# Two-layer graph network with weighted max and sum edge aggregation

A Trainium2 kernel in raw Bass, and a series of changes to it. Each change is traced through the code, then its result is given.

Each of the 128 partitions walks 1,563 edges in two phases, a running maximum in phase 0 and a running sum in phase 1. For a step, the row comes from G (filled by indirect gathers on the GPSIMD queue), from XR, or from one-hot matmuls; the scalar engine scales it by the edge weight into PSUM, and the vector engine's `combine` folds it into S, three slots of 16 steps that the sync engine stores to `scan1` or `scan2`. The tensor engine does the projections, transposes, degree histogram and one-hot products, and `fix_runs` and `node_rows` then join runs across partitions and gather one row per node. U and CP are reused: XR rows of U, once read, give way to LO1, SE, HOT and ROWS. Explicit semaphores order the engines against one another: s_g for gathers, s_mul for scaled rows, s_cmb for combined steps and s_sst for stores.

## The inputs

The reference program's inputs, by name, type and shape:

~~~text
x: float32 [12500, 128]
src: int32 [200000]
dst: int32 [200000]
edge_attr_128: float32 [200000, 128]
edge_weight: float32 [200000]
L0_gnn_W_pool: float32 [128, 128]
L0_gnn_b_pool: float32 [128]
L0_gnn_W1_self: float32 [128, 128]
L0_gnn_W1_neigh: float32 [128, 128]
L0_gnn_b1: float32 [128]
L0_gnn_W2_self: float32 [128, 128]
L0_gnn_W2_neigh: float32 [128, 128]
L0_gnn_b2: float32 [128]
~~~

## The kernel

This version passes the check below. Parts that the changes do not touch are left out, as marked.

~~~python
from contextlib import ExitStack
import concourse.bass as bass
from concourse import mybir
P = 128
D = 128
N = 12500
E = 200000
NT = 98
NP = NT * P
TS = 1563
EP = TS * P
T = 16
NB = (TS + T - 1) // T
GT = 4
NGR = (NT + GT - 1) // GT
NG = 16
NX = 16
NS = 3
RW = D + 1
NRS = 3
K = 88
LOADS = [1, 1, 2, 4, 5, 6, 6]
NGX = NGR + K // GT
XAT = {128 + 6 * i: i for i in range(K)}
SEQ = [t for t in range(TS) if t not in XAT]
NJ = NT // 2
SPL = 40
SPL1 = 160
Q1 = [(0, 568 + 64 * i, 64) for i in range(15)]
Q2 = [(1, SPL + 59 * i, 59) for i in range(25)]
QUADS = Q1 + Q2
QN = len(QUADS)
K1 = len(Q1) * NJ
NHOT = 4
def quad_steps(u):
    phase, t, n = QUADS[u]
    t = (t + n + 25) // 4 * 4
    while t % 16 == 8 or phase == 0 and any(t + i in XAT for i in range(4)):
        t += 4
    return range(t, t + 4)
def quad_mul(u):
    return QUADS[u][0] * TS + quad_steps(u)[-1] + 1
PICKS = {(phase, t + j * n // NJ): [] for phase, t, n in QUADS for j in range(NJ)}
for u, (phase, t, n) in enumerate(QUADS):
    for j in range(NJ):
        PICKS[phase, t + j * n // NJ].append((u, j))
SOURCES = {(phase, max(t // T - 3, 0)): u for u, (phase, t, n) in enumerate(QUADS)}
TAKEN = {(phase, t + n + 7): u for u, (phase, t, n) in enumerate(QUADS)}
READ = {(phase, t + n + 11): u for u, (phase, t, n) in enumerate(QUADS)}
SPLIT = [(g, k) for r in range(0, NGR, 2) for k in range(3) for g in range(r, min(r + 2, NGR))]
SPLIT_STEPS = [{n: SPL1 + 4 * n for n in range(len(SPLIT))}, {n: n // 2 for n in range(len(SPLIT))}]
SPLIT_PLACES = [{t: [n for n in places if places[n] == t] for t in places.values()} for places in SPLIT_STEPS]
assert max(SPLIT_PLACES[1]) < SPL
SCALAR_LAG = 6
PAT = {(QUADS[u][0], t): (u, i) for u in range(QN) for i, t in enumerate(quad_steps(u))}
GORD = [(0, t) for t in SEQ if (0, t) not in PAT] + [(1, t) for t in range(TS) if (1, t) not in PAT]
SLOT = {pt: n for n, pt in enumerate(GORD)}
AT = {t: n for n, t in enumerate(SEQ)}
H0 = 3
HE = 92
HS = 34
def slot_of(phase, t):
    return SLOT.get((phase, t))
def column(t):
    return XAT[t] if t in XAT else K + AT[t]
NEG = -1.0e38
TINY = 1e-12
ALU = mybir.AluOpType
ACT = mybir.ActivationFunctionType
# ... lines 70 to 72 left out
TWO = 0x40000000
U8 = mybir.dt.uint8
def tiles_of(g):
    if g >= NGR:
        return range(NGR * GT + (g - NGR) * GT, NGR * GT + (g - NGR + 1) * GT)
    return range(g * GT, min(g * GT + GT, NT))
def steps_of(b):
    return range(b * T, min(b * T + T, TS))
def hist_of(b):
    early = 2 * (HS - H0)
    if b < HS:
        return [k for k in (2 * (b - H0), 2 * (b - H0) + 1) if k >= 0]
    return [k for k in range(early, NB) if HS + (k - early) * (HE - HS) // (NB - early) == b]
AHEAD = 16
OWN_FIRST, OWN_EACH = 120, 57
OWN = {OWN_FIRST + OWN_EACH * g: g for g in range(NGR + 1)}
assert max(OWN) + AHEAD < TS and OWN_FIRST > len(SPLIT) + AHEAD
def own_groups(b):
    return [g for g in range(3 * b, 3 * b + 3) if 0 <= g < NGR]
def own_load_block(g):
    return (OWN_FIRST + OWN_EACH * g - AHEAD) // T - 2
def own_store_block(g):
    return (OWN_FIRST + OWN_EACH * (g + 1)) // T + 1
def build(nc, x, src, srcq, dstx, ew, w_pool, b_pool, w1s, w1n, b1, w2s, w2n, b2, out):
    feat = nc.dram_tensor("feat_tab", (NP, D), F32).ap()
    htab = nc.dram_tensor("h_tab", (NP, D), F32).ap()
    scan1 = nc.dram_tensor("scan1", (EP, RW), F32).ap()
    scan2 = nc.dram_tensor("scan2", (EP, D), F32).ap()
    own1tab = nc.dram_tensor("own1_tab", (NP, D), F32).ap()
    owntab = nc.dram_tensor("own_tab", (NP, D), F32).ap()
    codes = nc.dram_tensor("codes", (QN, 8 * P), BF16).ap()
    with ExitStack() as ctx:
        def sb(name, shape, dt=F32):
            return ctx.enter_context(nc.sbuf_tensor(name, shape, dt))
        def ps(name, shape, dt=F32):
            return ctx.enter_context(nc.psum_tensor(name, shape, dt))
        def sem(name):
            return ctx.enter_context(nc.semaphore(name))
        A = sb("A", [P, NT, D])
        AB = A[:, :, :].rearrange("p n d -> p (n d)").bitcast(BF16).rearrange("p (n k d) -> p n k d", k=2, d=D)
        G = sb("G", [P, NG, D])
        S = sb("S", [P, NS, T, RW])
        S2 = S[:, :, :, :].rearrange("p n t d -> p n (t d)")[:, :, 0:T * D].rearrange("p n (t d) -> p n t d", d=D)
        SR = (S, S2)
        TMP = S[:, NS - 1, :, :].rearrange("p t d -> p (t d)")[:, 0:TS]
        SRC = sb("SRC", [P, TS], I32)
        nh, nl = T * NT, T * P
        CP = sb("CP", [P, nh + nl])
        CUR = CP[:, 0:TS].bitcast(I32)
        PRV = CP[:, nh:nh + TS].bitcast(I32)
        HI = CP[:, 0:nh].bitcast(BF16).rearrange("p (k n t) -> p k n t", k=4, t=8)
        LO = CP[:, nh:nh + nl].bitcast(BF16).rearrange("p (k n t) -> p k n t", k=4, t=8)
        EW = sb("EW", [P, TS])
        M = sb("M", [P, TS])
        C = sb("C", [P, TS])
        WS = sb("WS", [P, TS])
        HL = sb("HL", [P, TS + 1])
        HB = HL[:, :].bitcast(BF16)[:, 0:TS]
        LB = HL[:, :].bitcast(BF16)[:, TS + 1:2 * TS + 1]
        U = sb("U", [P, K * D])
        XR = U[:, :].rearrange("p (k d) -> p k d", d=D)
        LO1 = U[:, 0:NT * P // 2].bitcast(BF16).rearrange("p (n d) -> p n d", d=D)
        PB = (U[:, NT * P // 2:NT * P // 2 + 28 * P], CP[:, 0:28 * P])
        SE = [v[:, 0:8 * P].rearrange("p (k n) -> p k n", k=2) for v in PB]
        HOT = [v[:, 8 * P:24 * P].bitcast(BF16).rearrange("p (k n) -> p k n", k=NHOT) for v in PB]
        ROWS = [v[:, 24 * P:28 * P] for v in PB]
        at = [0]
        def part(*shape):
            n = 1
            for k in shape:
                n *= k
            at[0] += n
            assert at[0] <= K * D
            v = U[:, at[0] - n:at[0]]
            return v.rearrange("p (a b c) -> p a b c", b=shape[1], c=shape[2])
        NR = part(NRS, GT, RW)
        NTT = part(2, GT, P)
        RST = part(3, GT, D)
        X = part(3, GT, D)
        LU = (K * D - at[0]) // (GT * P // 2) * GT
        LOU = U[:, at[0]:at[0] + LU * P // 2].bitcast(BF16).rearrange("p (n d) -> p n d", d=D)
        LOH = HL[:, 0:(NT - LU) * P // 2].bitcast(BF16).rearrange("p (n d) -> p n d", d=D)
        BB = sb("BB", [P, D])
# ... lines 156 to 158 left out
        QX = first[:, 0:8 * P]
        QB = first[:, 8 * P:12 * P].bitcast(BF16)
        F = sb("F", [P, 3, GT, D])
        FR = sb("FR", [P, RW])
        CX = sb("CX", [P, P + 1])
        W = sb("W", [P, 5, D])
        BO = [sb(f"BO{i}", [P, D]) for i in range(2)]
# ... lines 166 to 181 left out
        iot = scr[:, :].bitcast(I32)
        eps5 = sb("eps5", [P, 1])
        neg = sb("neg", [P, 1])
        st6 = sb("st6", [P, 2, GT, 6])
# ... lines 186 to 225 left out
        s_fst = [sem(f"s_fst{i}") for i in range(3)]
        s_v = sem("s_v")
        s_dg = sem("s_dg")
        s_bc = sem("s_bc")
        s_q = sem("s_q")
        s_g = [sem(f"s_g{i}") for i in range(NG)]
        s_xg = [sem(f"s_xg{i}") for i in range(NX)]
        s_mul = sem("s_mul")
        s_cmb = sem("s_cmb")
        s_wc = sem("s_wc")
        s_ws = sem("s_ws")
# ... lines 237 to 241 left out
        s_hist = sem("s_hist")
        s_hc = sem("s_hc")
        s_cum = sem("s_cum")
        s_e = sem("s_e")
# ... lines 246 to 250 left out
        s_fg = sem("s_fg")
        s_ff = sem("s_ff")
        s_fs = sem("s_fs")
        s_n = [sem(f"s_n{i}") for i in range(NRS * GT)]
        s_sc = sem("s_sc")
        s_mt = sem("s_mt")
        s_nt = sem("s_nt")
        s_mm = sem("s_mm")
        s_rst = sem("s_rst")
        s_ssq = sem("s_ssq")
        s_nsq = sem("s_nsq")
        s_rn = sem("s_rn")
        s_hn = sem("s_hn")
        s_hst = [sem(f"s_hst{i}") for i in range(3)]
        s_qt = sem("s_qt")
        s_qh = sem("s_qh")
        s_qp = sem("s_qp")
        s_qc = sem("s_qc")
        s_x2 = [sem(f"s_xx{i}") for i in range(3)]
# ... lines 270 to 283 left out
        def rows(tab, g):
            n = len(tiles_of(g))
            return tab[g * GT * P:(g * GT + n) * P, :].rearrange("(j p) d -> p j d", p=P)
        def uses(slot, n, of):
            return len(range(slot, of, n))
        def all_done(eng, sems, of, times=1):
            for i, s in enumerate(sems):
                eng.wait_ge(s, 16 * uses(i, len(sems), of) * times)
        def arrived(eng, sems, i, of=0, times=1):
            n = len(sems)
            eng.wait_ge(sems[i % n], 16 * (times * uses(i % n, n, of) + i // n + 1))
        iota2 = pC[:, :].bitcast(BF16).rearrange("p (n t) -> p n t", t=8)
        def bank(g):
            return g % 2 if g < NGR else 0
        def low_tile(phase, j):
            if phase == 0:
                return LO1[:, j, :]
            return LOU[:, j, :] if j < LU else LOH[:, j - LU, :]
        def third(phase, g, k):
            r = tiles_of(g)
            a, c = r[0], r[-1] + 1
            if k < 2:
                return AB[:, a:c, k, :]
            if phase == 0:
                return LO1[:, a:c, :]
            return LOU[:, a:c, :] if c <= LU else LOH[:, a - LU:c - LU, :]
        def split_done(eng, phase, g, k):
            before = phase * 3 * len(range(g % 2, NGR, 2))
            eng.wait_ge(s_sd[g % 2], before + 3 * (g // 2) + k + 1)
        def scaled(t):
            return (pT, pM)[t // 4 % 2][1][:, t % 4, :]
        def picked(u):
            second = (pR[0], pC)[QUADS[u][0]]
            return (pM[0][:, :, :].rearrange("p a b -> p (a b)"), second[:, :])[u % 2]
        def sources(phase):
            return (pR[1], pH)[phase][:, :]
        def raw(g):
            if g >= NGR:
                return XR[:, (g - NGR) * GT:(g - NGR + 1) * GT, :]
            return A[:, g * GT:g * GT + len(tiles_of(g)), :]
        def in_quad(bank, n):
            return bank[:, 0:n * P].rearrange("p (k n) -> p k n", k=n)
        def turned(g):
            return F[:, g % 3, :, :] if g >= NGR else raw(g)
        def projected(g):
            return raw(g) if g >= NGR else F[:, g % 3, 0:len(tiles_of(g)), :]
        def raw_arrived(eng, g):
            if g >= NGR:
                for i in range((g - NGR) * GT, (g - NGR + 1) * GT):
                    arrived(eng, s_xg, i)
            else:
                eng.wait_ge(s_x[max(i for i in range(len(LOADS)) if sum(LOADS[:i]) <= g)], 16)
        block = ctx.enter_context(nc.Block())
        @block.sync
        def _(sp):
            def load_x(g):
                sp.dma_start(X[:, g % 3, 0:len(tiles_of(g)), :], rows(x, g)).then_inc(s_x2[g % 3], 16)
            sp.dma_start(SRC[:, 0:K], src[:, 0:K]).then_inc(s_srcx, 16)
            g = 0
            for i, n in enumerate(LOADS):
                a, c = g * GT, min((g + n) * GT, NT)
                sp.dma_start(A[:, a:c, :], x[a * P:c * P, :].rearrange("(j p) d -> p j d", p=P)).then_inc(s_x[i], 16)
                g += n
# ... lines 347 to 349 left out
                if i == 3:
                    sp.dma_start(SRC[:, K:TS], src[:, K:TS]).then_inc(s_src, 16)
                    sp.dma_start(CUR[:, :], dstx[1:EP + 1].rearrange("(p t) -> p t", p=P)).then_inc(s_dst, 16)
                    sp.dma_start(PRV[:, :], dstx[0:EP].rearrange("(p t) -> p t", p=P)).then_inc(s_dst, 16)
                    sp.dma_start(EW[:, :], ew.rearrange("(p t) -> p t", p=P)).then_inc(s_ew, 16)
                    sp.dma_start(QX[0:QN, 4 * P:8 * P].bitcast(I32), srcq).then_inc(s_qi, 16)
            for i, b in enumerate((b1, b2)):
# ... lines 357 to 364 left out
            def store_blocks(phase):
# ... lines 366 to 368 left out
                for b in range(NB):
# ... lines 370 to 377 left out
                    if phase:
                        for g in range(NGR):
                            if b == own_load_block(g):
                                load_nodes(g)
                            if b == own_store_block(g):
                                store_own(g)
                    sp.wait_ge(s_cmb, phase * TS + r[-1] + 1)
                    if phase == 0:
                        sp.wait_ge(s_wc, b + 1)
                    sp.dma_start(tab[:, r[0]:r[-1] + 1, :], SR[phase][:, b % NS, 0:len(r), 0:w])\
                        .then_inc(s_sst[b % NS], 16)
            def load_nodes(g):
                if g >= 3:
                    sp.wait_ge(s_qt, g - 2)
                sp.dma_start(RST[:, g % 3, 0:len(tiles_of(g)), :], rows(htab, g)).then_inc(s_ring[g % 3], 16)
            def store_own(g):
                sp.wait_ge(s_qc, g + 1)
                sp.dma_start(rows(owntab, g), F[:, g % 3, 0:len(tiles_of(g)), :]).then_inc(s_os[g % 3], 16)
            def load_own(g):
                sp.dma_start(RST[:, g % 3, 0:len(tiles_of(g)), :], rows(owntab, g)).then_inc(s_ring[g % 3], 16)
            def load_sources(u):
                phase = QUADS[u][0]
                if phase == 0:
                    sp.wait_ge(s_mul, max(t for t, i in XAT.items() if i * D < NT * P // 2 + 8 * P) + 1)
                else:
                    sp.wait_ge(s_hist, NB)
                if u >= 2:
                    sp.wait_ge(s_o2, (u - 2) * NJ + 1)
                sp.dma_start(SE[phase][:, u % 2, :].bitcast(BF16), codes[u:u + 1, :].to_broadcast([P, 8 * P]))\
                    .then_inc(s_si[u % 2], 16)
            def store_own1(g):
                sp.wait_ge(s_rc, g + 1)
                if g >= 3:
                    arrived(sp, s_os, g - 3)
                sp.dma_start(rows(own1tab, g), raw(g)).then_inc(s_os[g % 3], 16)
            def load_feat(g):
                arrived(sp, s_os, g)
                if g >= 3:
                    arrived(sp, s_ring, g - 3)
                sp.dma_start(raw(g), rows(feat, g)).then_inc(s_ring[g % 3], 16)
            def load_own1(g):
                if g >= 3:
                    sp.wait_ge(s_rst, g - 2)
                sp.dma_start(X[:, g % 3, 0:len(tiles_of(g)), :], rows(own1tab, g)).then_inc(s_ring[g % 3], 16)
# ... lines 422 to 445 left out
        def _(pool):
            pool.memset(ident[:, :], 0.0).then_inc(s_cst, 1)
            pool.memset(ones[:, :], 1.0).then_inc(s_cst, 1)
            pool.memset(upper[:, :], 1.0).then_inc(s_cst, 1)
            pool.iota(iot[:, :], pattern=[[1, P]], base=0, channel_multiplier=0).then_inc(s_cst, 1)
            pool.iota(ki[:, :], pattern=[[P, NT]], base=0, channel_multiplier=1).then_inc(s_cst, 1)
            pool.iota(qi[:, :], pattern=[[0, 1]], base=-1, channel_multiplier=TS).then_inc(s_cst, 1)
            pool.wait_ge(s_cst, 6)
            pool.affine_select(out=ident[:, :], in_=ident[:, :], compare_op=ALU.not_equal, fill=1.0,
                               base=0, pattern=[[1, P]], channel_multiplier=-1).then_inc(s_cst, 1)
            pool.affine_select(out=upper[:, :], in_=upper[:, :], compare_op=ALU.is_ge, fill=0.0,
                               base=0, pattern=[[1, P]], channel_multiplier=-1).then_inc(s_cst, 1)
            def gather(dst, table, idx, s):
                pool.indirect_dma_start(out=dst, out_offset=None, in_=table,
                                        in_offset=bass.IndirectOffsetOnAxis(ap=idx, axis=0)).then_inc(s, 16)
            def edge_phase(phase):
                table = (feat, htab)[phase]
                for t in [t for ph, t in GORD if ph == phase]:
                    n = slot_of(phase, t)
                    if n >= NG:
                        ph, before = GORD[n - NG]
                        pool.wait_ge(s_mul, ph * TS + before + 1)
                    c = column(t)
                    gather(G[:, n % NG, :], table, SRC[:, c:c + 1], s_g[n % NG])
            def fix_runs(phase):
                tab = (scan1, scan2)[phase]
                w = (RW, D)[phase]
                all_done(pool, s_sst, NB, phase + 1)
                if phase == 0:
                    pool.wait_ge(s_q, 1)
                gather(FR[:, 0:w], tab, q[:, 0:1], s_fg)
                pool.wait_ge(s_ff, phase + 1)
                pool.indirect_dma_start(out=tab, out_offset=bass.IndirectOffsetOnAxis(ap=q[:, 0:1], axis=0),
                                        in_=FR[:, 0:w], in_offset=None).then_inc(s_fs, 16)
                pool.wait_ge(s_fs, 16 * (phase + 1))
            def node_rows(phase):
                tab = (scan1, scan2)[phase]
                w = (RW, D)[phase]
                if phase == 0:
                    pool.wait_ge(s_e, 1)
                for j in range(NT):
                    g = j // GT
                    if j % GT == 0 and g >= NRS:
                        pool.wait_ge(s_mt, phase * NGR + g - NRS + 1)
                        if phase == 0:
                            pool.wait_ge(s_sc, g - NRS + 1)
                    gather(NR[:, g % NRS, j % GT, 0:w], tab, eidx[:, j:j + 1], s_n[j % (NRS * GT)])
            pool.wait_ge(s_srcx, 16)
            for t, i in XAT.items():
                if i >= NX:
                    pool.wait_ge(s_xg[i % NX], 16 * (i // NX))
                gather(XR[:, i, :], x, SRC[:, i:i + 1], s_xg[i % NX])
            pool.wait_ge(s_src, 16)
            all_done(pool, s_fst, NGR)
            edge_phase(0)
            fix_runs(0)
            node_rows(0)
            all_done(pool, s_hst, NGR)
            edge_phase(1)
            fix_runs(1)
            node_rows(1)
        @block.scalar
        def _(act):
            def deviation(g):
                r = tiles_of(g)
                act.wait_ge(s_var, g + 1)
                act.activation(sd[:, r[0]:r[-1] + 1], mv[:, r[0]:r[-1] + 1, 1], ACT.Sqrt,
                               bias=eps5[:, 0:1]).then_inc(s_sq, 1)
            def normalise(g):
                act.wait_ge(s_st, g + 1)
                for j in tiles_of(g):
                    v = raw(g)[:, j % GT, :]
                    ins = act.activation(v, v, ACT.Relu, scale=rstd[:, j:j + 1], bias=nmr[:, j:j + 1])
                ins.then_inc(s_norm, 1)
            def rectify(g):
                act.wait_ge(s_add, g + 1)
                act.activation(projected(g), projected(g), ACT.Relu).then_inc(s_feat, 1)
            act.wait_ge(s_v, 1)
            for i in range(NGR + 3):
                if i < NGR:
# ... lines 526 to 530 left out
                if i == 13:
                    act.wait_ge(s_m, 1)
                    act.activation(C[:, :], M[:, :], ACT.Identity, scale=-NEG, bias=neg[:, 0:1]).then_inc(s_c, 1)
            def multiply(phase, t):
                n = slot_of(phase, t)
# ... lines 536 to 538 left out
                    v = pT[0][:, i, :]
                elif n is None:
                    act.wait_ge(s_feat, NGR + XAT[t] // GT + 1)
                    v = XR[:, XAT[t], :]
                else:
                    arrived(act, s_g, n)
                    v = G[:, n % NG, :]
                if t % 4 == 0 and (phase or t >= 8):
                    act.wait_ge(s_cmb, phase * TS + max(t - 4, 0))
                act.activation(scaled(t), v, ACT.Copy, scale=EW[:, t:t + 1]).then_inc(s_mul, 1)
                if (phase, t) in TAKEN:
                    u = TAKEN[phase, t]
                    act.wait_ge(s_od, (u + 1) * NJ)
                    act.wait_ge(s_pq, u)
                    act.activation(ROWS[phase], picked(u), ACT.Copy).then_inc(s_ac, 1)
            def split(phase, t):
                for n in SPLIT_PLACES[phase].get(t - SCALAR_LAG, ()):
                    g, k = SPLIT[n]
                    if g % 2 == 0:
                        act.wait_ge(s_sp, phase * len(SPLIT) + n + 1)
                        if phase == 0:
                            act.wait_ge(s_mul, t + 1)
                        act.activation(third(phase, g, k), in_quad(pR[0], len(tiles_of(g))),
                                       ACT.Copy).then_inc(s_sd[0], 1)
            act.wait_ge(s_ew, 16)
            act.wait_ge(s_h0, NGR)
            all_done(act, s_fst, NGR)
            for b in range(NB):
                r = steps_of(b)
                for t in r:
                    multiply(0, t)
# ... lines 570 to 572 left out
                if b >= NS:
                    arrived(act, s_sst, b - NS)
                act.activation(S[:, b % NS, 0:len(r), D], WS[:, r[0]:r[-1] + 1], ACT.Copy).then_inc(s_wc, 1)
                if b == 1:
                    act.activation(HB[:, :], PRV, ACT.Copy)
                    act.activation(LB[:, :], CUR, ACT.Copy).then_inc(s_hl, 1)
                if 0 <= b - 1 < NGX - NGR:
                    deviation(NGR + b - 1)
                if 0 <= b - 2 < NGX - NGR:
                    normalise(NGR + b - 2)
                if 0 <= b - 5 < NGX - NGR:
                    rectify(NGR + b - 5)
            for g in range(NGR):
                r = tiles_of(g)
                act.wait_ge(s_rst, g + 1)
                for j in r:
                    ins = act.activation(F[:, g % 3, j % GT, :], RST[:, g % 3, j % GT, :], ACT.Square,
                                         accum_out=ss[:, j:j + 1])
                ins.then_inc(s_ssq, 1)
                act.wait_ge(s_ssq, g + 1)
                act.activation(nr[:, r[0]:r[-1] + 1], ss[:, r[0]:r[-1] + 1], ACT.Sqrt).then_inc(s_nsq, 1)
                act.wait_ge(s_rn, g + 1)
                for j in r:
                    ins = act.activation(A[:, j, :], RST[:, g % 3, j % GT, :], ACT.Relu,
                                         scale=rn[:, j:j + 1])
                ins.then_inc(s_hn, 1)
            act.wait_ge(s_nt, NGR)
            all_done(act, s_hst, NGR)
            for b in range(NB):
                for t in steps_of(b):
                    multiply(1, t)
                    split(1, t)
                    if t in OWN:
                        g = OWN[t]
                        if g < NGR:
                            n = len(tiles_of(g))
                            act.wait_ge(s_qt, g + 1)
                            act.activation(NTT[:, g % 2, 0:n, :], in_quad(pR[0], n), ACT.Copy).then_inc(s_qh, 1)
        @block.vector
        def _(dve):
            chain = [0]
            def link(ins):
                chain[0] += 1
                ins.then_inc(s_v, 1)
                dve.wait_ge(s_v, chain[0])
            dve.memset(neg[:, :], NEG)
            link(dve.memset(eps5[:, :], 1e-5))
            def stats(g):
                raw_arrived(dve, g)
                for j in tiles_of(g):
                    ins = dve.bn_stats(st6[:, g % 2, j % GT, :], raw(g)[:, j % GT, :])
                link(ins)
                for j in tiles_of(g):
                    ins = dve.bn_aggr(mv[:, j, :], st6[:, g % 2, j % GT, :])
                ins.then_inc(s_var, 1)
            def scales(g):
                r = tiles_of(g)
                c = slice(r[0], r[-1] + 1)
                dve.wait_ge(s_sq, g + 1)
                link(dve.reciprocal(rstd[:, c], sd[:, c]))
                dve.scalar_tensor_tensor(out=nmr[:, c], in0=mv[:, c, 0], scalar=-1.0, in1=rstd[:, c],
                                         op0=ALU.mult, op1=ALU.mult).then_inc(s_st, 1)
            def turn(g):
                dve.wait_ge(s_tp, g + 1)
                if g == NGR:
                    all_done(dve, s_fst, NGR)
                if g >= NGR + 3:
                    dve.wait_ge(s_pm, g - 2)
                dve.tensor_copy(turned(g), pT[bank(g)][:, 0:len(tiles_of(g)), :]).then_inc(s_h0, 1)
            def add_bias(g):
                dve.wait_ge(s_pm, g + 1)
                if 3 <= g < NGR:
                    arrived(dve, s_fst, g - 3)
                n = len(tiles_of(g))
                dve.tensor_tensor(projected(g), pM[bank(g)][:, 0:n, :],
                                  BB[:, :].unsqueeze(1).to_broadcast([P, n, D]), ALU.add).then_inc(s_add, 1)
            dve.wait_ge(s_bb, 16)
            for i in range(NGR + 3):
# ... lines 651 to 661 left out
                if i == 14:
                    dve.wait_ge(s_qi, 16)
                    ints = QX[0:QN, :].bitcast(I32)
                    link(dve.tensor_scalar(ints[:, 0:4 * P], ints[:, 4 * P:8 * P], P, None, ALU.add))
                    link(dve.tensor_scalar(ints, ints, 16, TWO, ALU.logical_shift_left, ALU.bitwise_or))
                    dve.tensor_copy(QB[0:QN, :], QX[0:QN, :]).then_inc(s_qe, 1)
            dve.wait_ge(s_ew, 16)
# ... lines 669 to 671 left out
            def prelude():
                dve.tensor_copy(TMP[:, :], CUR[:, :])
                link(dve.tensor_copy(qb[:, :], qi[:, :]))
                dve.tensor_tensor(eqf[:, :], TMP[:, 0:1], TMP[:, TS - 1:TS], ALU.is_equal)
                link(dve.tensor_scalar(WS[:, :], TMP[:, :], TMP[:, 0:1], None, ALU.is_equal, ALU.add,
                                       accum_out=cnt[:, :]))
                link(dve.tensor_tensor(ac[:, :], eqf[:, :], M[:, 0:1], ALU.mult))
                dve.tensor_tensor(q[:, :], qb[:, :], cnt[:, :], ALU.add).then_inc(s_q, 1)
                link(dve.tensor_tensor_scan(TMP[:, :], M[:, :], EW[:, :], 0.0, ALU.mult, ALU.add))
                again = S[:, 1, :, :].rearrange("p t d -> p (t d)")[:, 0:4 * P]
                dve.tensor_copy(again.bitcast(BF16).rearrange("p (n t) -> p n t", t=8),
# ... lines 683 to 690 left out
                dve.wait_ge(s_bc, 1)
                link(dve.tensor_copy(abc[:, :], pC[:, 0:P]))
                link(dve.tensor_scalar(cbc[:, :], abc[:, :], -NEG, NEG, ALU.mult, ALU.add))
                link(dve.tensor_tensor_scan(cwx[:, 1:P + 1], abc[:, :], pC[:, P:2 * P], 0.0, ALU.mult, ALU.add))
                link(dve.tensor_tensor(scr[:, :], cwx[:, 0:P], ident[:, :], ALU.mult))
                link(dve.tensor_reduce(cw1[:, :], scr[:, :], mybir.AxisListType.X, ALU.add))
                dve.tensor_scalar(CUR[:, :], CUR[:, :], 127, None, ALU.bitwise_and)
                link(dve.tensor_copy(pC[:, :], again))
                dve.tensor_tensor_scan(WS[:, :], M[:, :], EW[:, :], cw1[:, 0:1], ALU.mult,
                                       ALU.add).then_inc(s_ws, 1)
            def combine(phase, t):
                b, i = t // T, t % T
                g = scaled(t)
                o = SR[phase][:, b % NS, i, 0:D]
                if i == 0 and b >= NS:
                    arrived(dve, s_sst, b - NS, phase * NB)
                elif i == 0 and phase:
                    dve.wait_ge(s_sst[b], 16 * uses(b, NS, NB))
                if t % 4 == 0:
                    dve.wait_ge(s_mul, phase * TS + min(t + 4, TS))
                if t == 0:
                    dve.tensor_copy(o, g).then_inc(s_cmb, 1)
                    return
                dve.drain()
                prev = SR[phase][:, (t - 1) // T % NS, (t - 1) % T, 0:D]
                if phase == 0:
                    ins = dve.scalar_tensor_tensor(out=o, in0=prev, scalar=C[:, t:t + 1], in1=g,
                                                   op0=ALU.add, op1=ALU.max)
                else:
                    ins = dve.scalar_tensor_tensor(out=o, in0=prev, scalar=M[:, t:t + 1], in1=g,
                                                   op0=ALU.mult, op1=ALU.add)
                ins.then_inc(s_cmb, 1)
            def one_hots(k):
                r = steps_of(k)
                n = len(r)
                if k >= 2:
                    dve.wait_ge(s_hist, k - 1)
                for h in range(0, n, 8):
                    m = min(8, n - h)
                    c = slice(r[0] + h, r[0] + h + m)
                    v = 2 * (k % 2) + h // 8
                    dve.tensor_tensor(HI[:, v, :, 0:m], HB[:, c].unsqueeze(1).to_broadcast([P, NT, m]),
                                      iota2[:, 0:NT, 0:m], ALU.is_equal)
                    ins = dve.tensor_tensor(LO[:, v, :, 0:m], LB[:, c].unsqueeze(1).to_broadcast([P, P, m]),
                                            iota2[:, :, 0:m], ALU.is_equal)
                ins.then_inc(s_oh, 1)
            def run_ends():
                dve.wait_ge(s_hist, NB)
                dve.tensor_copy(deg[:, :], pH[:, 0:NT]).then_inc(s_hc, 1)
                dve.wait_ge(s_hc, 1)
                dve.tensor_scalar(has[:, :], deg[:, :], 1.0, None, ALU.min)
                link(dve.tensor_scalar(ef[:, :], deg[:, :], 1.0, None, ALU.max))
                link(dve.reciprocal(rdeg[:, :], ef[:, :]))
            def run_indices():
                dve.wait_ge(s_cum, 1)
                link(dve.tensor_copy(tot[:, :], pC[:, 0:NT]))
                link(dve.tensor_tensor_scan(inc[:, :], ones[:, 0:NT], tot[:, :], 0.0, ALU.mult, ALU.add))
                link(dve.scalar_tensor_tensor(out=ef[:, :], in0=inc[:, :], scalar=-1.0, in1=tot[:, :],
                                              op0=ALU.add, op1=ALU.subtract))
                link(dve.tensor_tensor(inc[:, :], ef[:, :], pC[:, 256:256 + NT], ALU.add))
                dve.tensor_scalar(eidx[:, :], inc[:, :], 0.0, None, ALU.max).then_inc(s_e, 1)
            def carry(phase):
                w = (abc, cbc)[phase == 0]
                dve.wait_ge(s_lt, phase + 1)
                dve.tensor_tensor_scan(CX[:, 1:P + 1], w[:, :], pC[:, 0:P], 0.0,
                                       (ALU.mult, ALU.add)[phase == 0],
                                       (ALU.add, ALU.max)[phase == 0]).then_inc(s_cx, 1)
                dve.wait_ge(s_cp, phase + 1)
                link(dve.tensor_scalar(scr[:, :], pC[:, P:2 * P], (M, C)[phase == 0][:, 0:1], None,
                                       (ALU.mult, ALU.add)[phase == 0]))
                dve.wait_ge(s_fg, 16 * (phase + 1))
                dve.tensor_tensor(FR[:, 0:D], FR[:, 0:D], scr[:, :],
                                  (ALU.add, ALU.max)[phase == 0]).then_inc(s_ff, 1)
            def pick(u, j):
                phase, k = QUADS[u][0], u * NJ + j
                if j == 0:
                    arrived(dve, s_si, u)
                    dve.wait_ge(s_o2, k)
                    link(dve.tensor_copy(sources(phase), SE[phase][:, u % 2, :]))
                if k >= NHOT:
                    dve.wait_ge(s_od, max(phase * K1, k - NHOT + 1))
                dve.tensor_scalar(HOT[phase][:, k % NHOT, :], sources(phase).bitcast(BF16), kcode[:, j:j + 1], None,
                                  ALU.is_equal).then_inc(s_o2, 1)
            def split(phase, t):
                for n in SPLIT_PLACES[phase].get(t, ()):
                    g, k = SPLIT[n]
                    if g % 2:
                        if (phase, g, k) == (1, 1, 0):
                            all_done(dve, s_hst, NGR)
                        dve.wait_ge(s_sp, phase * len(SPLIT) + n + 1)
                        dve.tensor_copy(third(phase, g, k), in_quad(pR[1], len(tiles_of(g)))).then_inc(s_sd[1], 1)
            def add_own1(g):
                dve.wait_ge(s_rp, g + 1)
                n = len(tiles_of(g))
                dve.tensor_tensor(raw(g), in_quad(pR[g % 2], n), BO[0][:, :].unsqueeze(1).to_broadcast([P, n, D]),
                                  ALU.add).then_inc(s_rc, 1)
            def keep_own(g):
                dve.wait_ge(s_qp, g + 1)
                if g >= 3:
                    arrived(dve, s_os, g - 3, NGR)
                n = len(tiles_of(g))
                dve.tensor_tensor(F[:, g % 3, 0:n, :], in_quad(pR[1], n),
                                  BO[1][:, :].unsqueeze(1).to_broadcast([P, n, D]), ALU.add).then_inc(s_qc, 1)
# ... lines 794 to 834 left out
            def copy_rows(phase, g):
                n = len(tiles_of(g))
                dve.wait_ge(s_mt, phase * NGR + g + 1)
                dve.tensor_copy(NTT[:, g % 2, 0:n, :], pT[g % 2][:, 0:n, :]).then_inc(s_nt, 1)
            def own_part(phase, j):
                return (X, RST)[phase][:, j // GT % 3, j % GT, :]
            def add_scaled(phase, g, to):
                dve.wait_ge(s_mm, phase * NGR + g + 1)
                arrived(dve, s_ring, g, NGR, (1, 3)[phase])
                for j in tiles_of(g):
                    ins = dve.scalar_tensor_tensor(out=to[:, j % GT, :], in0=pM[g % 2][:, j % GT, :],
                                                   scalar=(sc1, sc2)[phase][:, j:j + 1], in1=own_part(phase, j),
                                                   op0=ALU.mult, op1=ALU.add)
                return ins
            for i in range(NGR + 1):
                if i >= 1:
                    g = i - 1
                    if g >= 3:
                        dve.wait_ge(s_hn, g - 2)
                    add_scaled(0, g, RST[:, g % 3, :, :]).then_inc(s_rst, 1)
                if i < NGR:
                    node_scales(i)
# ... lines 857 to 886 left out
        def _(pe):
            def project(o, lhs, w):
                return pe.matmul(o, lhs, W[:, w, :], start=True, stop=True)
            def turn(g):
                pe.wait_ge(s_norm, g + 1)
                if g >= 2:
                    pe.wait_ge(s_h0, g - 1 if g < NGR else g)
                for j in tiles_of(g):
                    ins = pe.transpose(pT[bank(g)][:, j % GT, :], raw(g)[:, j % GT, :], ident[:, :])
                ins.then_inc(s_tp, 1)
            def pool_features(g):
                pe.wait_ge(s_h0, g + 1)
                if g >= 2:
                    pe.wait_ge(s_add, g - 1 if g < NGR else g)
                for j in tiles_of(g):
                    ins = project(pM[bank(g)][:, j % GT, :], turned(g)[:, j % GT, :], 0)
                ins.then_inc(s_pm, 1)
# ... lines 904 to 911 left out
            def histogram(k):
                pe.wait_ge(s_oh, k + 1)
                r = steps_of(k)
                for i, t in enumerate(r):
                    v = 2 * (k % 2) + i // 8
                    ins = pe.matmul(pH[:, 0:NT], LO[:, v, :, i % 8], HI[:, v, :, i % 8],
                                    start=(t == 0), stop=(t == TS - 1))
                ins.then_inc(s_hist, 1)
            def read_picked(u):
                pe.wait_ge(s_ac, u + 1)
                if u >= 1:
                    pe.wait_ge(s_mul, quad_mul(u - 1))
                for i in range(4):
                    ins = pe.transpose(pT[0][:, i, :], ROWS[QUADS[u][0]][:, i * P:(i + 1) * P], ident[:, :])
                ins.then_inc(s_pq, 1)
# ... lines 927 to 945 left out
            def project_own1(g):
                if g >= 2:
                    pe.wait_ge(s_rc, g - 1)
                n = len(tiles_of(g))
                for i, j in enumerate(tiles_of(g)):
                    ins = project(in_quad(pR[g % 2], n)[:, i, :], A[:, j, :], 1)
                ins.then_inc(s_rp, 1)
            def split(phase, n):
                g, k = SPLIT[n]
                o = in_quad(pR[g % 2], len(tiles_of(g)))
                if k:
                    split_done(pe, phase, g, k - 1)
                    pe.matmul(o, nident[:, :], third(phase, g, k - 1), start=False, stop=True,
                              skip_group_check=True).then_inc(s_sp, 1)
                else:
                    if phase == 0:
                        pe.wait_ge(s_rc, NGR)
                        arrived(pe, s_ring, g)
                    if g >= 2:
                        split_done(pe, phase, g - 2, 2)
                    pe.matmul(o, ident[:, :], raw(g), start=True, stop=True).then_inc(s_sp, 1)
            for b in range(NB):
# ... lines 968 to 977 left out
                for t in steps_of(b):
# ... lines 979 to 984 left out
                    if t == T * (HE + 2):
                        pe.wait_ge(s_hc, 1)
                        pe.matmul(pC[:, 256:256 + NT], upper[:, :], deg[:, :], start=True, stop=True)
                        pe.matmul(pC[:, 0:NT], ones[:, :], deg[:, :], start=True,
                                  stop=True).then_inc(s_cum, 1)
            def carry(phase):
                pe.wait_ge(s_cmb, (phase + 1) * TS)
                last = TS - 1
                pe.transpose(pC[:, 0:P], SR[phase][:, last // T % NS, last % T, 0:D], ident[:, :]).then_inc(s_lt, 1)
                pe.wait_ge(s_cx, phase + 1)
                pe.transpose(pC[:, P:2 * P], CX[:, 0:P], ident[:, :]).then_inc(s_cp, 1)
# ... lines 996 to 1011 left out
            def turn_own(g):
                if g >= 1:
                    pe.wait_ge(s_qh, g)
                arrived(pe, s_ring, g, NGR, 2)
                n = len(tiles_of(g))
                for i in range(n):
                    ins = pe.transpose(in_quad(pR[0], n)[:, i, :], RST[:, g % 3, i, :], ident[:, :])
                ins.then_inc(s_qt, 1)
            def project_own(g):
                pe.wait_ge(s_qh, g + 1)
                if g >= 1:
                    pe.wait_ge(s_qc, g)
                n = len(tiles_of(g))
                for i in range(n):
                    ins = project(in_quad(pR[1], n)[:, i, :], NTT[:, g % 2, i, :], 3)
                ins.then_inc(s_qp, 1)
# ... lines 1028 to 1041 left out
_NAMES = ["x", "src", "srcq", "dstx", "ew", "w_pool", "b_pool", "w1s", "w1n", "b1", "w2s", "w2n", "b2"]
def kernel(x, src, dst, edge_attr_128, edge_weight, L0_gnn_W_pool, L0_gnn_b_pool, L0_gnn_W1_self,
# ... lines 1044 to 1046 left out
    from concourse.bass_utils import run_bass_kernel_spmd
    def filled(a, before, n, value):
        a = np.asarray(a)
        o = np.full((n,) + a.shape[1:], value, a.dtype)
        o[before:before + a.shape[0]] = a
        return o
# ... lines 1053 to 1062 left out
    for name, a in zip(_NAMES, given):
        a = np.ascontiguousarray(np.asarray(a))
        arrays[f"in_{name}"] = a
        args.append(nc.dram_tensor(f"in_{name}", a.shape, mybir.dt.from_np(a.dtype), kind="ExternalInput").ap())
    out = nc.dram_tensor("out_0", (NP, D), F32, kind="ExternalOutput").ap()
# ... lines 1068 to 1071 left out
~~~

## The check

Each version is built for the chip and then run in the instruction-level simulator with its race detector on. The run must end, and the outputs must be finite and agree with the reference within bounds. A version can fail by a data race (a PSUM bank conflict among them), a semaphore race, a deadlock, NaN or inf, wrong values, a read of memory that it has not written, or a refusal by the build. The simulator fills memory that was never written with NaN and refuses most reads of bytes that still belong to an earlier tile.

## Change 1, to the kernel above

~~~diff
--- before.py
+++ after.py
@@ -13,7 +13,7 @@
 NB = (TS + T - 1) // T
 GT = 4
 NGR = (NT + GT - 1) // GT
-NG = 16
+NG = 20
 NX = 16
 NS = 3
 RW = D + 1
@@ -711,7 +711,7 @@
                 if t == 0:
                     dve.tensor_copy(o, g).then_inc(s_cmb, 1)
                     return
-                dve.drain()
+                dve.wait_ge(s_cmb, phase * TS + t)
                 prev = SR[phase][:, (t - 1) // T % NS, (t - 1) % T, 0:D]
                 if phase == 0:
                     ins = dve.scalar_tensor_tensor(out=o, in0=prev, scalar=C[:, t:t + 1], in1=g,
~~~

The change raises NG from 16 to 20, which enlarges G and the s_g list, and makes combine wait on s_cmb where it called drain. Two things are to be checked: whether the s_cmb count awaited at each step of combine is reached and covers the write of prev, and whether the larger G and the added s_g semaphores fit in what the core has.

In this kernel `combine` adds 1 to s_cmb at every step, through the `tensor_copy` at t == 0 and the `scalar_tensor_tensor` afterwards. Before step t, phase * 1563 + t steps have been issued, all on the vector engine ahead of the new wait. The awaited `phase * TS + t` is the count that step t - 1 brings. The Trainium skill's PSUM page says an increment attached to an engine instruction fires on its completion, so `prev` is in S before it is read.

G grows by 4 * 512 = 2,048 bytes a partition. The tensors allocated on printed lines then take 193,692 bytes, of about 212,992 usable by the Trainium skill's SBUF page. The other names in use, `ident`, `scr`, `deg`, `mv` and the like, sized by the columns indexed on them, add about 13,200; `first`, whose definition is left out, is taken to be a view and not counted.

s_g gains four semaphores; the names on printed lines, lists counted in full, come to 136, against the 256 on the core, of which some are reserved. G, the list and `n % NG` all follow NG, so slot and count still agree.

Verdict: it passes the check.

Result: the version passed the check.

## Change 2, to the kernel above

This one passes the check and is taken as given; a later change starts from it.

~~~diff
--- before.py
+++ after.py
@@ -13,7 +13,7 @@
 NB = (TS + T - 1) // T
 GT = 4
 NGR = (NT + GT - 1) // GT
-NG = 16
+NG = 20
 NX = 16
 NS = 3
 RW = D + 1
@@ -21,7 +21,7 @@
 K = 88
 LOADS = [1, 1, 2, 4, 5, 6, 6]
 NGX = NGR + K // GT
-XAT = {128 + 6 * i: i for i in range(K)}
+XAT = {128 + 5 * i: i for i in range(K)}
 SEQ = [t for t in range(TS) if t not in XAT]
 NJ = NT // 2
 SPL = 40
@@ -31,15 +31,19 @@
 QUADS = Q1 + Q2
 QN = len(QUADS)
 K1 = len(Q1) * NJ
-NHOT = 4
+NHOT = 6
 def quad_steps(u):
     phase, t, n = QUADS[u]
     t = (t + n + 25) // 4 * 4
     while t % 16 == 8 or phase == 0 and any(t + i in XAT for i in range(4)):
         t += 4
     return range(t, t + 4)
+def through(phase, t):
+    return phase * TS + min(t // 4 * 4 + 4, TS)
+def ends_group(t):
+    return t % 4 == 3 or t == TS - 1
 def quad_mul(u):
-    return QUADS[u][0] * TS + quad_steps(u)[-1] + 1
+    return through(QUADS[u][0], quad_steps(u)[-1])
 PICKS = {(phase, t + j * n // NJ): [] for phase, t, n in QUADS for j in range(NJ)}
 for u, (phase, t, n) in enumerate(QUADS):
     for j in range(NJ):
@@ -117,7 +121,7 @@
         TMP = S[:, NS - 1, :, :].rearrange("p t d -> p (t d)")[:, 0:TS]
         SRC = sb("SRC", [P, TS], I32)
         nh, nl = T * NT, T * P
-        CP = sb("CP", [P, nh + nl])
+        CP = sb("CP", [P, (12 + 4 * NHOT) * P])
         CUR = CP[:, 0:TS].bitcast(I32)
         PRV = CP[:, nh:nh + TS].bitcast(I32)
         HI = CP[:, 0:nh].bitcast(BF16).rearrange("p (k n t) -> p k n t", k=4, t=8)
@@ -132,10 +136,11 @@
         U = sb("U", [P, K * D])
         XR = U[:, :].rearrange("p (k d) -> p k d", d=D)
         LO1 = U[:, 0:NT * P // 2].bitcast(BF16).rearrange("p (n d) -> p n d", d=D)
-        PB = (U[:, NT * P // 2:NT * P // 2 + 28 * P], CP[:, 0:28 * P])
+        nq = (12 + 4 * NHOT) * P
+        PB = (U[:, NT * P // 2:NT * P // 2 + nq], CP[:, 0:nq])
         SE = [v[:, 0:8 * P].rearrange("p (k n) -> p k n", k=2) for v in PB]
-        HOT = [v[:, 8 * P:24 * P].bitcast(BF16).rearrange("p (k n) -> p k n", k=NHOT) for v in PB]
-        ROWS = [v[:, 24 * P:28 * P] for v in PB]
+        HOT = [v[:, 12 * P:nq].bitcast(BF16).rearrange("p (k n) -> p k n", k=NHOT) for v in PB]
+        ROWS = [v[:, 8 * P:12 * P] for v in PB]
         at = [0]
         def part(*shape):
             n = 1
@@ -257,7 +262,6 @@
         s_nt = sem("s_nt")
         s_mm = sem("s_mm")
         s_rst = sem("s_rst")
-        s_ssq = sem("s_ssq")
         s_nsq = sem("s_nsq")
         s_rn = sem("s_rn")
         s_hn = sem("s_hn")
@@ -464,7 +468,7 @@
                     n = slot_of(phase, t)
                     if n >= NG:
                         ph, before = GORD[n - NG]
-                        pool.wait_ge(s_mul, ph * TS + before + 1)
+                        pool.wait_ge(s_mul, through(ph, before))
                     c = column(t)
                     gather(G[:, n % NG, :], table, SRC[:, c:c + 1], s_g[n % NG])
             def fix_runs(phase):
@@ -545,7 +549,9 @@
                     v = G[:, n % NG, :]
                 if t % 4 == 0 and (phase or t >= 8):
                     act.wait_ge(s_cmb, phase * TS + max(t - 4, 0))
-                act.activation(scaled(t), v, ACT.Copy, scale=EW[:, t:t + 1]).then_inc(s_mul, 1)
+                ins = act.activation(scaled(t), v, ACT.Copy, scale=EW[:, t:t + 1])
+                if ends_group(t):
+                    ins.then_inc(s_mul, t % 4 + 1)
                 if (phase, t) in TAKEN:
                     u = TAKEN[phase, t]
                     act.wait_ge(s_od, (u + 1) * NJ)
@@ -557,7 +563,7 @@
                     if g % 2 == 0:
                         act.wait_ge(s_sp, phase * len(SPLIT) + n + 1)
                         if phase == 0:
-                            act.wait_ge(s_mul, t + 1)
+                            act.drain()
                         act.activation(third(phase, g, k), in_quad(pR[0], len(tiles_of(g))),
                                        ACT.Copy).then_inc(s_sd[0], 1)
             act.wait_ge(s_ew, 16)
@@ -586,10 +592,9 @@
                 r = tiles_of(g)
                 act.wait_ge(s_rst, g + 1)
                 for j in r:
-                    ins = act.activation(F[:, g % 3, j % GT, :], RST[:, g % 3, j % GT, :], ACT.Square,
+                    act.activation(F[:, g % 3, j % GT, :], RST[:, g % 3, j % GT, :], ACT.Square,
                                          accum_out=ss[:, j:j + 1])
-                ins.then_inc(s_ssq, 1)
-                act.wait_ge(s_ssq, g + 1)
+                act.drain()
                 act.activation(nr[:, r[0]:r[-1] + 1], ss[:, r[0]:r[-1] + 1], ACT.Sqrt).then_inc(s_nsq, 1)
                 act.wait_ge(s_rn, g + 1)
                 for j in r:
@@ -610,13 +615,10 @@
                             act.activation(NTT[:, g % 2, 0:n, :], in_quad(pR[0], n), ACT.Copy).then_inc(s_qh, 1)
         @block.vector
         def _(dve):
-            chain = [0]
             def link(ins):
-                chain[0] += 1
-                ins.then_inc(s_v, 1)
-                dve.wait_ge(s_v, chain[0])
+                dve.drain()
             dve.memset(neg[:, :], NEG)
-            link(dve.memset(eps5[:, :], 1e-5))
+            dve.memset(eps5[:, :], 1e-5).then_inc(s_v, 1)
             def stats(g):
                 raw_arrived(dve, g)
                 for j in tiles_of(g):
@@ -709,7 +711,7 @@
                 if t % 4 == 0:
                     dve.wait_ge(s_mul, phase * TS + min(t + 4, TS))
                 if t == 0:
-                    dve.tensor_copy(o, g).then_inc(s_cmb, 1)
+                    dve.tensor_copy(o, g)
                     return
                 dve.drain()
                 prev = SR[phase][:, (t - 1) // T % NS, (t - 1) % T, 0:D]
@@ -719,7 +721,8 @@
                 else:
                     ins = dve.scalar_tensor_tensor(out=o, in0=prev, scalar=M[:, t:t + 1], in1=g,
                                                    op0=ALU.mult, op1=ALU.add)
-                ins.then_inc(s_cmb, 1)
+                if ends_group(t):
+                    ins.then_inc(s_cmb, t % 4 + 1)
             def one_hots(k):
                 r = steps_of(k)
                 n = len(r)
@@ -737,7 +740,7 @@
             def run_ends():
                 dve.wait_ge(s_hist, NB)
                 dve.tensor_copy(deg[:, :], pH[:, 0:NT]).then_inc(s_hc, 1)
-                dve.wait_ge(s_hc, 1)
+                dve.drain()
                 dve.tensor_scalar(has[:, :], deg[:, :], 1.0, None, ALU.min)
                 link(dve.tensor_scalar(ef[:, :], deg[:, :], 1.0, None, ALU.max))
                 link(dve.reciprocal(rdeg[:, :], ef[:, :]))
~~~

## Change 3, on top of change 2

This one passes the check and is taken as given; later changes start from it.

~~~diff
--- before.py
+++ after.py
@@ -402,7 +402,7 @@
             def load_sources(u):
                 phase = QUADS[u][0]
                 if phase == 0:
-                    sp.wait_ge(s_mul, max(t for t, i in XAT.items() if i * D < NT * P // 2 + 8 * P) + 1)
+                    sp.wait_ge(s_mul, through(0, max(t for t, i in XAT.items() if i * D < NT * P // 2 + 8 * P)))
                 else:
                     sp.wait_ge(s_hist, NB)
                 if u >= 2:
~~~

## Change 4, on top of change 3

~~~diff
--- before.py
+++ after.py
@@ -615,10 +615,13 @@
                             act.activation(NTT[:, g % 2, 0:n, :], in_quad(pR[0], n), ACT.Copy).then_inc(s_qh, 1)
         @block.vector
         def _(dve):
+            chain = [0]
             def link(ins):
-                dve.drain()
+                chain[0] += 1
+                ins.then_inc(s_v, 1)
+                dve.wait_ge(s_v, chain[0])
             dve.memset(neg[:, :], NEG)
-            dve.memset(eps5[:, :], 1e-5).then_inc(s_v, 1)
+            link(dve.memset(eps5[:, :], 1e-5))
             def stats(g):
                 raw_arrived(dve, g)
                 for j in tiles_of(g):
@@ -711,9 +714,9 @@
                 if t % 4 == 0:
                     dve.wait_ge(s_mul, phase * TS + min(t + 4, TS))
                 if t == 0:
-                    dve.tensor_copy(o, g)
+                    dve.tensor_copy(o, g).then_inc(s_cmb, 1)
                     return
-                dve.drain()
+                dve.wait_ge(s_cmb, phase * TS + t)
                 prev = SR[phase][:, (t - 1) // T % NS, (t - 1) % T, 0:D]
                 if phase == 0:
                     ins = dve.scalar_tensor_tensor(out=o, in0=prev, scalar=C[:, t:t + 1], in1=g,
~~~

The change restores the s_v count in link, adds an s_cmb increment at t == 0, and makes combine wait on s_cmb where it called drain. Two things are to be checked: whether s_cmb reaches phase * TS + t before every step when ends_group decides which steps increment it, and whether its running total still matches the counts that other engines await.

Under `t == 0` the `tensor_copy` now adds 1 to s_cmb; later steps add only `if ends_group(t)`, at t % 4 == 3 or t == 1562. In phase 0, step 0 brings s_cmb to 1. Step 1 awaits 1, passes, and adds nothing. Step 2 awaits `phase * TS + t` = 2, while s_cmb is 1. The next increment is the 4 attached to step 3, which the vector engine issues behind step 2's wait, and no other engine's printed code increments s_cmb.

The others stop in turn. `multiply` at t = 8 awaits s_cmb 4, so s_mul stays at 8; the gather into the slot that step 8 used awaits 12; the store of block 0 awaits 16. The circle is closed on `combine(0, 2)` itself.

The total is a second fault: a phase would add 1,564 rather than TS. Counts would run 1, 5, 9, and each awaited multiple of four would still be crossed by its own group's increment. That is never reached, because step 2 comes before the first group ends. The restored s_v chain still gives the scalar engine its 1.

Verdict: it deadlocks.

Result: the version deadlocked.

~~~text
DeadlockException: Deadlock detected!
simulate(): machine quiescent with 45 timeline(s) still parked — deadlock:
  core 0 I-129: parked on SemWait { wait: SyncWait { sync_type: semaphore, id: 168, ant_name: Some("s_cmb"), wait_mode: sem_ge_imm, wait_value: Some(16), wait_reg: None }, receive_overhead_ns: 0 }
  core 0 I-13963: parked on SemWait { wait: SyncWait { sync_type: semaphore, id: 168, ant_name: Some("s_cmb"), wait_mode: sem_ge_imm, wait_value: Some(4), wait_reg: None }, receive_overhead_ns: 8 }
  core 0 I-13965: parked on DeviceAcquire { device: Engine { engine: Activation, component: WAIT_STAGE }, role: OTHER, parts: DeviceParts { mask: 65535, mode: 0 } }
  core 0 I-13967: parked on DeviceAcquire { device: Engine { engine: Activation, component: WAIT_STAGE }, role: OTHER, parts: DeviceParts { mask: 65535, mode: 0 } }
[cut]
~~~

## Change 5, on top of change 3

~~~diff
--- before.py
+++ after.py
@@ -402,7 +402,7 @@
             def load_sources(u):
                 phase = QUADS[u][0]
                 if phase == 0:
-                    sp.wait_ge(s_mul, through(0, max(t for t, i in XAT.items() if i * D < NT * P // 2 + 8 * P)))
+                    sp.wait_ge(s_mul, through(0, max(t for t, i in XAT.items() if i * D < NT * P // 2 + nq)))
                 else:
                     sp.wait_ge(s_hist, NB)
                 if u >= 2:
~~~

The change widens the range of U that the phase 0 wait in load_sources covers, from the SE part to all nq columns, which raises the awaited s_mul count. Two things are to be checked: whether s_mul can reach that count before the stores of S queued behind the wait are issued, and whether SE is filled without pick blocking the steps that the wait needs.

With NHOT = 6, nq is 36 * 128 = 4,608, so the condition becomes i * 128 < 10,880 and the last row is 84, read at step 128 + 420 = 548. `through(0, 548)` is 552, the increment that `multiply` makes at step 551. SOURCES puts the first phase 0 load at block 32, and the stores of blocks 0 to 31 are ahead of it. Block b needs the store of block b - 3, both in `combine` and in the scalar engine's copy of WS into S. Blocks 32, 33 and 34 therefore need stores 29, 30 and 31, and steps through 559 run while store 32 is held back. Step 551 is inside that span; block 35, at step 560, is the first to need store 32.

`pick` waits for SE through `arrived(dve, s_si, u)` when j == 0, and the first key of PICKS is step 568. That is 17 steps after 551. `multiply` for the group at 548 awaits s_cmb 544, which `combine` brings at step 543, so no pick stands before any step the wait needs.

Verdict: it passes the check.

Result: the version passed the check.

## Change 6, on top of change 3

~~~diff
--- before.py
+++ after.py
@@ -13,7 +13,7 @@
 NB = (TS + T - 1) // T
 GT = 4
 NGR = (NT + GT - 1) // GT
-NG = 20
+NG = 16
 NX = 16
 NS = 3
 RW = D + 1
~~~

The change sets NG from 20 back to 16, giving G fewer slots, while s_mul still advances once per four-step group. Two things are to be checked: whether the group awaited through through(ph, before) never needs a gather queued behind that wait, and whether the slot and the s_g count used by edge_phase and multiply agree for every n across both phases.

GORD lists the gathered steps in order, and a gather with `n >= NG` awaits the group of `GORD[n - NG]`. With NG = 16 that group ends at most three steps later, so its gathers have index n - 13 or less and are already queued ahead. Steps of the group without a gather come from XR, gathered before `edge_phase(0)`, or from pT[0], written by `read_picked`; neither takes a slot of G. In the last group `min(..., TS)` makes the awaited count 1,563, which step 1562's increment of 3 produces.

SLOT numbers both phases without a gap: phase 0 takes 1,563 - 88 - 60 = 1,415 entries, so phase 1 starts at n = 1,415, slot 7. Gather n writes `G[:, n % NG, :]` and adds 16 to `s_g[n % NG]`; `arrived(act, s_g, n)` awaits 16 * (n // 16 + 1). For n = 1,415 that is 16 * 89, and slot 7 has been filled 89 times by then. A gather with n of 16 or more is issued only after `multiply` counted entry n - 16, which itself awaited that entry's arrival, so each slot has one gather in flight.

Verdict: it passes the check.

Result: the version passed the check.
